# A change to a kernel

A Trainium2 kernel in raw Bass. Each change is traced through the code before it is run; then its result is given, and at the end why.

## The inputs

From the reference program:

~~~python
kernel_name = 'mk_flamingo_gated_d1_seqx_r2_d42bd2'
~~~

The reference program's inputs, by name, type and shape:

~~~text
x: float32 [8, 224, 512]
ctx_1024: float32 [8, 750, 512]
g_xattn: float32 [1]
g_ffn: float32 [1]
L0_xattn_Wq: float32 [512, 512]
L0_xattn_Wkv: float32 [512, 1024]
L0_xattn_Wout: float32 [512, 512]
L0_xattn_gm: float32 [512]
L0_xattn_bm: float32 [512]
L0_xattn_gl: float32 [512]
L0_xattn_bl: float32 [512]
L0_ffn_W_fc: float32 [2048, 512]
L0_ffn_W_proj: float32 [512, 2048]
~~~

## The kernel

This version passes the check below. Parts that the changes do not touch are left out, as marked.

~~~python
from contextlib import ExitStack
import concourse.bass as bass
from concourse import mybir
F32 = mybir.dt.float32
F32R = mybir.dt.float32r
BF16 = mybir.dt.bfloat16
ALU = mybir.AluOpType
ACT = mybir.ActivationFunctionType
AX = mybir.AxisListType
P = 128
EPS = 1e-5
LOWEST = -3.0e38
# ... lines 13 to 15 left out
def flamingo_block(nc, x, ctx_in, g_xattn, g_ffn, Wq, Wkv, Wout, gm, bm, gl, bl, WfcT, WprojT, out):
    B, L, D = x.shape
    T = ctx_in.shape[1]
    F = WfcT.shape[1]
    DH = 64
    HEADS = D // DH
    DC = D // P
    LT = L // 2
    CTX_TILES = 6
    CT = T // CTX_TILES
    TILES = CTX_TILES + 2
    KEYS = T + L
    HALF = (KEYS // 2 + 1) // 2 * 2
    XO = 2
    PAIRS = HEADS // 2
# ... lines 31 to 35 left out
    ROWS = [CT] * CTX_TILES + [LT] * 2
# ... lines 37 to 40 left out
    VF = 6
    VL = TILES - VF
    GROUP_AT = [0, 4 * CT, KEYS]
    PASSES = ((0, 0), (0, 1), (1, 0))
    TG = 512
# ... lines 46 to 61 left out
    with keep:
        def sb(stack, name, shape, dt=F32):
            return stack.enter_context(nc.sbuf_tensor(name, shape, dt))
        def sem(name):
            return keep.enter_context(nc.semaphore(name))
        ident = sb(keep, "ident", [P, P])
        ident_b = sb(keep, "ident_b", [P, P], BF16)
        ones = sb(keep, "ones", [P, DH])
        gate_in = sb(keep, "gate_in", [P, 2])
        gate = sb(keep, "gate", [P, 2])
# ... lines 72 to 85 left out
        score = keep.enter_context(nc.psum_tensor("score", [P, 4, 512], F32))
        work = [keep.enter_context(nc.psum_tensor(f"work{i}", [P, 512], F32)) for i in range(2)]
        maxes = keep.enter_context(nc.psum_tensor("maxes", [P, 512], F32))
        heads_out = keep.enter_context(nc.psum_tensor("heads_out", [P, 512], F32))
# ... lines 90 to 102 left out
        vals = sb(a, "vals", [P, TILES, D])
# ... lines 104 to 106 left out
        on32 = sb(a, "on32", [P, L])
        oT = sb(a, "oT", [P, 2, PAIRS, L], F32R)
        wo = sb(a, "wo", [P, 2, DC, D], F32R)
        xres = sb(a, "xres", [P, 2, D])
# ... lines 111 to 161 left out
        def kq_bank(c, u, first):
            return work[kq_index(c, u, first) % 2]
        def value_bank(t):
# ... lines 165 to 174 stand in the diff
        vec_in = sem("vec_in")
        vec_mm = sem("vec_mm")
# ... lines 177 to 213 left out
        kq_done = sem("kq_done")
        v_mm = sem("v_mm")
        v_done = sem("v_done")
# ... lines 217 to 231 left out
        last_sum = sem("last_sum")
        pv_mm = sem("pv_mm")
        pv_done = sem("pv_done")
        rden_done = sem("rden_done")
        on_done = sem("on_done")
        ohi_done = sem("ohi_done")
        o_done = sem("o_done")
        wo_mm = sem("wo_mm")
        x1_done = [sem(f"x1_done{i}") for i in range(2)]
# ... lines 241 to 285 left out
        NA = B
# ... lines 287 to 395 left out
        def _(pe):
            def product(bank, lhs, rhs, chunks, passes=PASSES):
                n = 0
                for i, j in passes:
                    for k in range(chunks):
                        mm = pe.matmul(bank, lhs(i, k), rhs(j, k), start=(n == 0),
                                       stop=(n == len(passes) * chunks - 1))
                        n += 1
                return mm
            def transposes(b, g, first=False):
                pe.wait_ge(ln_done, (b - 1) * TILES + 4 * (g + 1))
                for k in range(DC):
                    if g == 1:
                        pe.wait_ge(xlo_done, b * 2 * DC + (k + 1))
                    elif not first:
                        pe.wait_ge(top_done, b * PAIRS * FOLDS - FOLDS - (2 if k < 2 else 0))
                    for t in range(4 * g, 4 * g + 4):
                        at = AT[t] - GROUP_AT[g]
# ... lines 414 to 420 stand in the diff
                        pe.wait_ge(xlo_done, b * 2 * DC + (4, 8)[u])
                    n = kq_index(c, u, first)
                    if n == 8:
                        pe.wait_ge(v_done, b * VF + 5)
                    elif n == 9:
                        pe.wait_ge(v_lat, b * VL + 1)
                    elif n == 10:
# ... lines 428 to 433 stand in the diff
                    ends = XO if with_shift(c, u, first) else 0
                    lo, hi = ((XO - ends, XO + HALF), (XO + HALF, XO + KEYS), (XO + T, XO + KEYS + ends))[u]
                    product(bank[:, 0:hi - lo], lambda i, k: (wk if u < 2 else wq)[:, i, k, cols],
                            lambda i, k: xT[:, i, k, lo:hi], DC).then_inc(kq_mm, 1)
# ... lines 438 to 447 stand in the diff
                else:
                    pe.wait_ge(kq_done, b * 12 + 9)
                product(value_bank(t)[0:ROWS[t], :], lambda i, k: xT[:, i, k, XO + AT[t]:XO + AT[t] + ROWS[t]],
                        lambda i, k: wv[:, i, k, :], DC).then_inc(v_mm, 1)
            def scores(b, p, half, first=False, last=False):
                s = p % 2
                pe.wait_ge(kq_done, b * 12 + (3 * p + 3))
                n = b * PAIRS + p
                for k in (2 * half, 2 * half + 1):
# ... lines 457 to 466 left out
                    for t in (2 * k, 2 * k + 1):
                        for n_, (i, j) in enumerate(PASSES):
                            for e in range(2):
                                rows = slice(e * DH, (e + 1) * DH)
                                mm = pe.matmul(score[0:ROWS[t], 2 * (k % 2) + e, t % 2 * L:(t % 2 + 1) * L],
                                               kst[rows, s, i, AT[t]:AT[t] + ROWS[t]], qst[rows, s, j, :],
                                               start=(n_ == 0), stop=(n_ == 2))
                    mm.then_inc(s_mm, 1)
            def max_transposes(b, p):
                pe.wait_ge(rmax_done, b * PAIRS + (p + 1))
                pe.transpose(maxes[0:QB, 0:P], rmax[:, :], ident[:, :]).then_inc(mxT_mm, 1)
# ... lines 478 to 512 stand in the diff
                bank = z_bank(g, i)
                for k in range(DC):
                    mm = pe.transpose(bank[:, k * P:(k + 1) * P], zt[:, i, k * P:(k + 1) * P], ident[:, :])
                mm.then_inc(zt_mm, 1)
            def up(g, j, lo=0, hi=len(PASSES)):
                n = TOK[g]
# ... lines 519 to 525 stand in the diff
                    pe.wait_ge(relu_done, g * FC + (j - 1))
                pe.wait_ge(*lo_ready(PIECES.index(("up", j))))
                for m in range(lo, hi):
                    w, a_ = PASSES[m]
                    for k in range(DC):
                        mm = pe.matmul(up_bank(j)[:, 0:n], wf[:, w, j, k * P:(k + 1) * P], zT[:, a_, k, 0:n],
                                       start=(m == 0 and k == 0), stop=(m == len(PASSES) - 1 and k == DC - 1))
                if hi == len(PASSES):
                    mm.then_inc(up_mm, 1)
            def down(g, j, ds=range(DC)):
                n = TOK[g]
                pe.wait_ge(h_lo, g * FC + (j + 1))
                if j == 0 and ds[0] == 0:
                    pe.wait_ge(y_done, g * DC)
                pe.wait_ge(*lo_ready(PIECES.index(("down", j))))
                for d in ds:
                    for m, (w, a_) in enumerate(PASSES):
                        mm = pe.matmul(score[:, d, 0:n], wp[:, w, j, d * P:(d + 1) * P], h_part(g, j, a_)[:, 0:n],
                                       start=(j == 0 and m == 0), stop=(j == FC - 1 and m == 2))
                    if j == FC - 1:
# ... lines 546 to 598 stand in the diff
                max_rows(b, 1)
                keys_queries(b, 2, (2,))
# ... lines 601 to 636 stand in the diff
                product(heads_out[:, :], lambda i, k: offsets[:, i, k, at:at + P], lambda i, k: w[:, i, k, :], DC,
                        passes=((0, 0), (1, 0), (0, 1))).then_inc(ready, 1)
            def row_columns(ready, done):
                pe.wait_ge(ready, 1)
                for c in range(DC):
                    mm = pe.transpose(heads_out[:, c * P:(c + 1) * P], vrow[:, c * P:(c + 1) * P], ident[:, :])
                mm.then_inc(done, 1)
            def first_transposes(*ts):
                for t in ts:
# ... lines 646 to 651 left out
                    for k in range(DC):
                        if g == 1 and t == 4:
                            pe.wait_ge(xlo_done, k + 1)
                        mm = pe.transpose(score[:, k, at:at + ROWS[t]], xin[0:ROWS[t], t, k * P:(k + 1) * P],
# ... lines 656 to 661 left out
            def first_keys():
# ... lines 663 to 672 left out
                for k in range(DC):
                    pe.wait_ge(xlo_done, k + 1)
                    mm = pe.matmul(bank, wk[:, 0, k, 0:P], xT[:, 1, k, 0:XO + HALF], start=False, stop=(k == DC - 1))
# ... lines 676 to 691 left out
            pe.wait_ge(kq_done, 4)
# ... lines 693 to 695 left out
            scores(0, 0, 1)
            keys_queries(0, 2, (1,), first=True)
# ... lines 698 to 700 left out
            values(0, 0)
            row_columns(v_row, v_shift_mm)
            values(0, 1)
            pe.wait_ge(v_shift, 1)
            max_transposes(0, 0)
# ... lines 706 to 715 stand in the diff
                for i in range(NT[g]):
                    if i < 2:
                        pe.wait_ge(relu_done, g * FC - 1 + i)
                    elif g > 1:
                        pe.wait_ge(fin_done, T0[min(g - 1, SMALL - 1)])
                    group_transpose(g, i)
            def last_down(at, n, bank, back, after):
# ... lines 723 to 725 left out
                for j in range(FC):
                    for m, (w, a_) in enumerate(PASSES):
                        mm = pe.matmul(score[:, bank, 0:n], wp[:, w, j, d * P:(d + 1) * P],
                                       h_part(FINAL, j, a_)[:, at:at + n],
                                       start=(j == 0 and m == 0), stop=(j == FC - 1 and m == 2))
                    if j == FC - 1:
                        mm.then_inc(y_mm, 1)
                    if j == after:
                        unit_back(back)
            def spikes_back(g, *tiles):
# ... lines 736 to 739 left out
                for i in tiles:
# ... lines 741 to 743 left out
                    for k in range(DC):
                        mm = pe.transpose(bank[:, k * P:(k + 1) * P], spikes[:, k * n + i * P:k * n + (i + 1) * P],
                                          ident_b[:, :])
                    mm.then_inc(spkT_mm, 1)
            def unit_back(u):
# ... lines 749 to 751 left out
                last = spikes[:, d * TG + at:d * TG + at + n]
# ... lines 753 to 755 left out
                for i in range(n // P):
                    tile = slice(i * P, (i + 1) * P)
                    if u == 0:
                        mm = pe.transpose(bank[:, tile], last[:, tile], ident_b[:, :])
                    else:
                        for k in range(5):
                            mm = pe.matmul(bank[:, tile], step_spikes(u)[:, k, tile] if k < 4 else last[:, tile],
# ... lines 763 to 842 left out
        def _(act):
            def copy_scores(b, p, *steps, first=False):
                if not first and steps[0] == 0:
                    act.wait_ge(pv_mm, b * PAIRS + (p - 1))
                    act.wait_ge(dsum_done, b * PAIRS + (p - 1))
                for k in steps:
                    act.wait_ge(s_mm, (b * PAIRS + p) * STEPS_S + (k + 1))
                    r = ROWS[2 * k]
                    for e in range(2):
                        act.activation(probs[0:r, (2 * p + e) % 4, 2 * k * L:(2 * k + 2) * L],
                                       score[0:r, 2 * (k % 2) + e, 0:2 * L], ACT.Copy).then_inc(s_copied, 1)
            def exponentials(b, h):
                act.wait_ge(sub_done, b * HEADS + (h + 1))
                act.activation(probs[0:CT, h % 4, 0:CTX_TILES * L], probs[0:CT, h % 4, 0:CTX_TILES * L], ACT.Exp)
                act.activation(probs[0:LT, h % 4, CTX_TILES * L:], probs[0:LT, h % 4, CTX_TILES * L:],
                               ACT.Exp).then_inc(exp_done, 1)
# ... lines 859 to 883 left out
            def variances(b, g):
                act.wait_ge(mv_done, b * TILES + 4 * (g + 1))
                act.activation(nmu[:, 4 * g:4 * g + 4], mv[:, 4 * g:4 * g + 4, 0], ACT.Copy, scale=-1.0)
                if g == 0:
                    act.activation(ve[:, 0:4], mv[:, 0:4, 1], ACT.Identity, bias=eps[:, 0:1]).then_inc(ve_done, 1)
                else:
                    act.activation(ve[:, 4:6], mv[:, 4:6, 1], ACT.Identity, bias=eps[:, 0:1])
                    act.activation(ve[:, 6:8], mv[:, 6:8, 1], ACT.Identity, bias=eps[:, 1:2],
                                   scale=1.0 + EPS).then_inc(ve_done, 1)
            def layer_norm(b, g):
                act.wait_ge(rstd_done, (b - 1) * 2 + (g + 1))
                for t in range(4 * g, 4 * g + 4):
                    r = ROWS[t]
                    act.activation(xin[0:r, t, :], xin[0:r, t, :], ACT.Identity, bias=nmr[0:r, t:t + 1],
                                   scale=rstd[0:r, t:t + 1]).then_inc(ln_done, 1)
            def copy_values(b, *ts):
                act.wait_ge(pv_mm, b * PAIRS)
                for t in ts:
                    act.wait_ge(v_mm, b * TILES + (t + 1))
                    act.activation(vals[0:ROWS[t], t, :], value_bank(t)[0:ROWS[t], :], ACT.Copy).then_inc(v_done, 1)
# ... lines 904 to 917 left out
            def heads_hi(b, p):
                act.wait_ge(on_done, b * PAIRS + (p + 1))
                act.wait_ge(wo_mm, b * 2)
                act.activation(oT[:, 0, p, :], on32[:, :], ACT.Identity,
                               bias=shift[:, 2, p, 0:1]).then_inc(ohi_done, 1)
            def group_hi(g, *tiles):
                for i in tiles:
                    act.wait_ge(zt_mm, T0[g] + (i + 1))
                    act.activation(zT[:, 0, :, i * P:(i + 1) * P],
                                   z_bank(g, i).rearrange("p (k r) -> p k r", k=DC),
                                   ACT.Copy).then_inc(z_hi, 1)
            def split_weights(*pieces):
                for n in pieces:
                    act.wait_ge(fw_in[n % SLOTS], 16 * (n // SLOTS + 1))
                    act.activation(piece(n, 0), stage(n), ACT.Copy).then_inc(fw_hi, 1)
# ... lines 933 to 941 left out
            def relus(g, *js):
                n = TOK[g]
                for j in js:
                    act.wait_ge(up_mm, g * FC + (j + 1))
                    if j < 2:
                        act.wait_ge(h_hi, g * FC)
                    else:
                        act.wait_ge(h_hi, g * FC + (j - 1))
                    act.activation(relu[:, j % 2, 0:n], up_bank(j)[:, 0:n], ACT.Relu).then_inc(relu_done, 1)
            def squares(g, j):
# ... lines 952 to 957 left out
                elif g < FINAL:
# ... lines 959 to 986 stand in the diff
                squares(0, 0)
                exponentials(b, 6)
                relus(0, 2)
                split_weights(5)
                exponentials(b, 7)
                squares(0, 1)
                relus(0, 3)
                act.wait_ge(last_sum, 4)
                act.wait_ge(pv_done, NA * PAIRS - 1)
                split_weights(6)
                squares(0, 2)
                heads_hi(b, 2)
                relus(0, 4)
                heads_hi(b, 3)
                act.wait_ge(pv_done, NA * PAIRS)
                split_weights(7, 8, 9)
                squares(0, 3)
                relus(0, 5)
                split_weights(10, 11)
                squares(0, 4)
# ... lines 1007 to 1055 stand in the diff
                        act.wait_ge(wk_in[k // 2], 16)
                    else:
# ... lines 1058 to 1060 left out
            def take_row(ready, done):
                act.wait_ge(ready, 1)
                act.activation(vrow[:, :], heads_out[:, :], ACT.Copy).then_inc(done, 1)
# ... lines 1064 to 1068 left out
            act.dma_start(xin[EVEN:CT, 0:4, :], first_tiles(0, 4)[EVEN:CT]).then_inc(ends_in[0], 16)
# ... lines 1070 to 1110 left out
            act.activation(gate[:, :], gate_in[:, :], ACT.Tanh).then_inc(gate_half, 1)
            act.wait_ge(w_lo[2], DC)
            act.wait_ge(w_lo[3], DC)
            copy_values(0, 0)
            act.wait_ge(v_shift_mm, 1)
            act.activation(shift[:, 2, :, 0:1], heads_out[:, :].rearrange("p (c r) -> p c r", c=DC)[:, :, LT:LT + 1],
                           ACT.Copy).then_inc(v_shift, 1)
            copy_values(0, 1)
# ... lines 1119 to 1125 stand in the diff
            last_batch(NA - 1)
            def take_y(g):
# ... lines 1128 to 1131 left out
                for d in range(DC):
                    act.wait_ge(y_mm, g * DC + (d + 1))
                    act.activation(y_at(g)[:, d * n:(d + 1) * n], score[:, d, 0:n], ACT.Copy).then_inc(y_done, 1)
# ... lines 1135 to 1175 left out
        def _(dve):
            def folds(b, p, *steps):
                n = (b * PAIRS + p) * FOLDS
                for k in steps:
                    dve.wait_ge(s_copied, (b * PAIRS + p) * COPIES + (2 * k + 2))
                    r = ROWS[2 * k]
                    for e in range(2):
                        other = probs[0:r, (2 * p + e) % 4, 0:2 * L] if k == 1 else top[0:r, e, :]
                        if k > 1:
                            dve.wait_ge(top_done, n + (2 * k - 3 + e))
                        dve.tensor_tensor(top[0:r, e, :], score[0:r, 2 * (k % 2) + e, 0:2 * L], other,
                                          ALU.max).then_inc(top_done, 1)
            def maxima(b, p):
                n = b * PAIRS + p
                squares = maxes[:, 0:2 * L]
                dve.wait_ge(top_done, n * FOLDS + FOLDS)
                dve.tensor_tensor(mx[:, :, :], top[:, :, 0:L], top[:, :, L:2 * L], ALU.max).then_inc(mx_done, 1)
                dve.wait_ge(mx_done, n + 1)
                dve.transpose(squares, mx[:, :, :].rearrange("p e l -> p (e l)")).then_inc(mxs_done, 1)
                dve.wait_ge(mxs_done, n + 1)
                dve.tensor_reduce(rmax[:, :], squares.rearrange("p (j a) -> p j a", a=SQ), AX.X,
                                  ALU.max).then_inc(rmax_done, 1)
            def query_maxima(b, p):
                dve.wait_ge(mxT_mm, b * PAIRS + (p + 1))
                four = maxes[0:QB, 0:P].rearrange("p (o i a) -> p o a i", o=1, a=SQ).to_broadcast([QB, P // SQ, SQ, P // SQ])
                dve.tensor_reduce(qmax[0:QB, :].rearrange("p (o a) -> p o a", a=SQ), four, AX.X,
                                  ALU.max).then_inc(qmax_done, 1)
# ... lines 1203 to 1206 left out
            def subtract(b, h):
                if h % 2 == 0:
                    row_maxima(b, h // 2)
                    dve.wait_ge(mrow_done, b * PAIRS + (h // 2 + 1))
                e = h % 2
                v = probs[0:CT, h % 4, :].rearrange("p (t l) -> p t l", t=TILES)
                row = maxes[0:CT, e * L:(e + 1) * L].rearrange("p (o l) -> p o l", o=1)
                dve.tensor_tensor(v, v, row.to_broadcast([CT, TILES, L]), ALU.subtract).then_inc(sub_done, 1)
            def kq_lo_parts(b, c, *us, first=False):
                s = c % 2
                for u in us:
                    bank = kq_bank(c, u, first)
                    dve.wait_ge(kq_hi, b * 12 + (kq_index(c, u, first) + 1))
                    if u < 2:
                        parts = ((0, HALF, 0),) if u == 0 else ((HALF, T, 0), (T, KEYS, 1))
# ... lines 1222 to 1227 left out
                    else:
                        dve.scalar_tensor_tensor(qst[:, s, 1, :], bank[:, 0:L], shift[:, 1, c, 1:2],
                                                 qst[:, s, 0, :].bitcast(F32),
                                                 ALU.add, ALU.subtract).then_inc(kq_done, 1)
            def latent_values(b, t):
                dve.wait_ge(pv_mm, b * PAIRS)
                dve.wait_ge(v_mm, b * TILES + (t + 1))
                dve.tensor_tensor(vals[0:LT, t, :], value_bank(t)[0:LT, :], vrow[0:LT, :],
                                  ALU.add).then_inc(v_lat, 1)
            def last_sums(b):
                v = probs[:, 2:4, :]
                dve.wait_ge(exp_done, b * HEADS + HEADS)
                dve.tensor_tensor(top[0:CT], v[0:CT, :, 0:2 * L], v[0:CT, :, 2 * L:4 * L], ALU.add).then_inc(last_sum, 1)
                dve.wait_ge(last_sum, 1)
                dve.tensor_tensor(top[0:CT], top[0:CT], v[0:CT, :, 4 * L:6 * L], ALU.add).then_inc(last_sum, 1)
                dve.wait_ge(last_sum, 2)
                dve.tensor_tensor(top[0:LT], top[0:LT], v[0:LT, :, 6 * L:8 * L], ALU.add).then_inc(last_sum, 1)
# ... lines 1245 to 1258 stand in the diff
                                         oT[:, 0, p, :].bitcast(F32), ALU.add, ALU.subtract).then_inc(o_done, 1)
            def statistics(b, go):
                ts = range(4 * go, 4 * go + 4)
                for t in ts:
                    dve.wait_ge(x_in[t], b * 16)
                    dve.bn_stats(bn[0:ROWS[t], t, :], xin[0:ROWS[t], t, :]).then_inc(bn_done, 1)
                dve.wait_ge(bn_done, b * TILES + (ts[-1] + 1))
                dve.tensor_copy(tick[:, 0:1], halfneg[:, 0:1])
                for t in ts:
                    dve.bn_aggr(mv[0:ROWS[t], t, :], bn[0:ROWS[t], t, :]).then_inc(mv_done, 1)
            def first_statistics(i):
# ... lines 1270 to 1273 left out
                for t in ts:
                    dve.bn_stats(bn[0:ROWS[t], t, :], xin[0:ROWS[t], t, :]).then_inc(bn_done, 1)
# ... lines 1276 to 1287 left out
            def lo_chunks(b, g):
                for k in range(DC):
                    dve.wait_ge(xhi_done, b * 2 * DC + (g * DC + k + 1))
                    parts = ((0, 4 * CT, 0),) if g == 0 else ((4 * CT, T, 0), (T, KEYS, 2))
                    at = GROUP_AT[g]
                    for lo, hi, v in parts:
                        ins = dve.scalar_tensor_tensor(xT[:, 1, k, XO + lo:XO + hi], score[:, k, lo - at:hi - at],
                                                       gain[:, v, k:k + 1],
# ... lines 1296 to 1305 stand in the diff
                for i in range(NT[g]):
                    dve.bn_stats(bn[:, i, :], zt[:, i, :]).then_inc(g_bn, 1)
# ... lines 1308 to 1311 left out
            def group_lo(g, *tiles):
                for i in tiles:
                    dve.wait_ge(z_hi, T0[g] + (i + 1))
                    dve.tensor_tensor(zT[:, 1, :, i * P:(i + 1) * P],
                                      z_bank(g, i).rearrange("p (k r) -> p k r", k=DC),
                                      zT[:, 0, :, i * P:(i + 1) * P].bitcast(F32),
                                      ALU.subtract).then_inc(z_lo, 1)
            def split_weights(*pieces):
                for n in pieces:
                    dve.wait_ge(fw_hi, n + 1)
                    dve.tensor_tensor(piece(n, 1), stage(n), piece(n, 0).bitcast(F32),
                                      ALU.subtract).then_inc(fw_lo, 1)
            def h_lo_part(g, j):
                n = TOK[g]
                dve.wait_ge(h_done, g * FC + (j + 1))
                dve.wait_ge(h_hi, g * FC + (j + 1))
# ... lines 1328 to 1333 stand in the diff
                kq_lo_parts(b, 2, 2)
# ... lines 1335 to 1359 stand in the diff
                last_sums(b)
                normalise(b, 2)
# ... lines 1362 to 1432 stand in the diff
                    dve.scalar_tensor_tensor(w[:, 1, k, :], staged[i][:, k, :], QSCALE if i == 1 else 1.0,
                                             w[:, 0, k, :].bitcast(F32), ALU.mult, ALU.subtract).then_inc(w_lo[i], 1)
            dve.memset(ones[:, :], 1.0).then_inc(const_ready, 1)
# ... lines 1436 to 1442 left out
            for i in range(2):
                dve.tensor_copy(tick[:, 1 + i:2 + i], halfneg[:, 0:1]).then_inc(x1_done[i], 1)
# ... lines 1445 to 1464 left out
            dve.tensor_tensor(offsets[:, 1, :, 0:LT], dshift[:, :].rearrange("p (k o) -> p k o", o=1)
                              .to_broadcast([P, DC, LT]), offsets[:, 0, :, 0:LT].bitcast(F32),
                              ALU.subtract).then_inc(dshift_done, 1)
# ... lines 1468 to 1470 left out
            kq_lo_parts(0, 1, 2, first=True)
            folds(0, 0, 2, 3)
            kq_lo_parts(0, 2, 0, first=True)
            maxima(0, 0)
            kq_lo_parts(0, 2, 1, first=True)
            query_maxima(0, 0)
            subtract(0, 0)
            folds(0, 1, 1)
            subtract(0, 1)
# ... lines 1480 to 1490 stand in the diff
                if g < FINAL:
                    n = DC * TOK[g] // 2
# ... lines 1493 to 1736 left out
~~~

## The check

Each version is built for the chip and then run in the instruction-level simulator with its race detector on. The run must end, and the outputs must be finite and agree with the reference within bounds. A version can fail by a data race, a semaphore race, a deadlock, NaN or inf, wrong values, a read of memory that it has not written, or a refusal by the build. The simulator fills memory that was never written with NaN and refuses most reads of bytes that still belong to an earlier tile.

## Change 1, to the kernel above

~~~diff
--- before.py
+++ after.py
@@ -165,10 +165,16 @@
             return work[(t + t // VF) % 2]
         def tile_bank(t):
             return score[:, t % 4, :]
-        def out_bank(b, i):
-            return (heads_out, maxes)[i][:, :] if isinstance(b, int) else work[i][:, :]
+        def out_bank(i, last):
+            return (heads_out, maxes)[i][:, :] if last else work[i][:, :]
         def up_bank(j):
             return work[j % 2]
+        def attend_at(p):
+            return heads_out[:, p % 2 * L:p % 2 * L + L]
+        def totals_at(p, last):
+            if p == PAIRS - 1 and not last:
+                return heads_out[:, 0:L]
+            return maxes[:, p % 2 * L:p % 2 * L + L]
         ident_ready = sem("ident_ready")
         const_ready = sem("const_ready")
         small_in = sem("small_in")
@@ -414,7 +420,7 @@
                         mm = pe.transpose(score[:, k, at:at + ROWS[t]], xin[0:ROWS[t], t, k * P:(k + 1) * P],
                                           ident[0:ROWS[t], 0:ROWS[t]])
                     mm.then_inc(tr_done, 1)
-            def keys_queries(b, c, us=range(3), first=False):
+            def keys_queries(b, c, us=range(3), first=False, after_out=True):
                 cols = slice(c * P, (c + 1) * P)
                 for u in us:
                     if c == 0 and u < 2:
@@ -428,6 +434,8 @@
                         pe.wait_ge(v_lat, b * VL + 2)
                     elif n == 11:
                         pe.wait_ge(kq_done, b * 12 + 10)
+                    elif n < 2 and after_out:
+                        pe.wait_ge(x1_done[n], b)
                     elif n >= 2 or not first:
                         pe.wait_ge(kq_done, b * 12 + (n - 1))
                     bank = kq_bank(c, u, first)
@@ -438,10 +446,7 @@
             def values(b, t):
                 if t < 2:
                     pe.wait_ge(kq_done, b * 12 + (7 + t))
-                elif t < 4:
-                    pe.wait_ge(v_done, b * VF + (t - 1))
                 elif t < 6:
-                    pe.wait_ge(x1_done[t - 4], b + 1)
                     pe.wait_ge(v_done, b * VF + (t - 1))
                 elif t == 6:
                     pe.wait_ge(v_done, b * VF + 6)
@@ -478,35 +483,40 @@
             def max_rows(b, p):
                 pe.wait_ge(qmax_done, b * PAIRS + (p + 1))
                 pe.matmul(maxes[:, 2 * L:2 * L + QB], qmax[:, :], ident[:, 0:QB], start=True, stop=True).then_inc(mxb_mm, 1)
-            def attend(b, p, bank=heads_out):
+            def attend(b, p):
+                bank = attend_at(p)
                 pe.wait_ge(v_done, b * VF + VF)
-                if bank is heads_out:
-                    pe.wait_ge(on_done, b * PAIRS + p)
+                if p > 1 or not isinstance(b, int) or b > 0:
+                    pe.wait_ge(on_done, b * PAIRS + (p - 1))
                 pe.wait_ge(exp_done, b * HEADS + (2 * p + 2))
                 for t in range(TILES):
                     if t >= VF:
                         pe.wait_ge(v_lat, b * VL + (t - VF + 1))
                     for e in range(2):
                         h = 2 * p + e
-                        mm = pe.matmul(bank[e * DH:(e + 1) * DH, 0:L], vals[0:ROWS[t], t, h * DH:(h + 1) * DH],
+                        mm = pe.matmul(bank[e * DH:(e + 1) * DH, :], vals[0:ROWS[t], t, h * DH:(h + 1) * DH],
                                        probs[0:ROWS[t], h % 4, t * L:(t + 1) * L],
                                        start=(t == 0), stop=(t == TILES - 1))
                 mm.then_inc(pv_mm, 1)
-            def totals(b, p, bank=heads_out):
-                if bank is heads_out:
+            def totals(b, p, last=False):
+                bank = totals_at(p, last)
+                if p < PAIRS - 1 or not last:
                     pe.wait_ge(dsum_done, b * PAIRS + (p + 1))
                 else:
                     pe.wait_ge(last_sum, 4)
+                if p == PAIRS - 1 and not last:
+                    pe.wait_ge(on_done, b * PAIRS + p)
                 for e in range(2):
-                    mm = pe.matmul(bank[e * DH:(e + 1) * DH, L:2 * L], ones[0:CT, :],
+                    mm = pe.matmul(bank[e * DH:(e + 1) * DH, :], ones[0:CT, :],
                                    dsum[0:CT, (2 * p + e) % 4, :], start=True, stop=True)
                 mm.then_inc(pv_done, 1)
-            def out_projection(b, last):
-                pe.wait_ge(o_done, b * PAIRS + PAIRS)
-                for i in range(2):
+            def out_projection(b, *parts, last=False):
+                for i in parts:
+                    if i == 0:
+                        pe.wait_ge(o_done, b * PAIRS + PAIRS)
                     if not last:
-                        pe.wait_ge(v_done, b * VF + (VF + i + 3))
-                    product(out_bank(b, i)[0:LT, :], lambda m, p: oT[:, m, p, i * LT:(i + 1) * LT],
+                        pe.wait_ge(kq_done, b * 12 + (23 + i))
+                    product(out_bank(i, last)[0:LT, :], lambda m, p: oT[:, m, p, i * LT:(i + 1) * LT],
                             lambda k, p: wo[:, k, p, :], PAIRS).then_inc(wo_mm, 1)
             def group_transpose(g, i):
                 pe.wait_ge(z_done, T0[g] + (i + 1))
@@ -519,7 +529,7 @@
                 if lo > 0:
                     pass
                 elif g == 0 and j < 2:
-                    pe.wait_ge(kq_done, NA * 12 - 1 + j)
+                    pe.wait_ge(x1_done[j], NA)
                 elif j < 2:
                     pe.wait_ge(relu_done, g * FC)
                 else:
@@ -546,53 +556,8 @@
                         mm.then_inc(y_mm, 1)
                     elif d == DC - 1:
                         mm.then_inc(down_mm, 1)
-            def batch(b):
-                values(b, 4)
-                values(b, 5)
-                max_transposes(b, 1)
-                keys_queries(b, 2, (2,))
-                values(b, 6)
-                max_rows(b, 1)
-                values(b, 7)
-                attend(b, 0)
-                totals(b, 0)
-                scores(b, 2, 0)
-                keys_queries(b, 3, (0,))
-                scores(b, 2, 1)
-                keys_queries(b, 3, (1, 2))
-                transposes(b + 1, 0)
-                attend(b, 1)
-                max_transposes(b, 2)
-                transposes(b + 1, 1)
-                keys_queries(b + 1, 0, (0,))
-                max_rows(b, 2)
-                scores(b, 3, 0)
-                keys_queries(b + 1, 0, (1,))
-                scores(b, 3, 1)
-                totals(b, 1)
-                keys_queries(b + 1, 0, (2,))
-                keys_queries(b + 1, 1, (0,))
-                attend(b, 2)
-                keys_queries(b + 1, 1, (1,))
-                max_transposes(b, 3)
-                keys_queries(b + 1, 1, (2,))
-                max_rows(b, 3)
-                scores(b + 1, 0, 0)
-                totals(b, 2)
-                keys_queries(b + 1, 2, (0, 1))
-                scores(b + 1, 0, 1)
-                attend(b, 3)
-                values(b + 1, 0)
-                values(b + 1, 1)
-                max_transposes(b + 1, 0)
-                totals(b, 3)
-                scores(b + 1, 1, 0)
-                max_rows(b + 1, 0)
-                values(b + 1, 2)
-                values(b + 1, 3)
-                scores(b + 1, 1, 1)
-                out_projection(b, False)
-            def last_batch(b):
+            def batch(b, first=False):
+                values(b, 3)
                 values(b, 4)
                 max_transposes(b, 1)
                 values(b, 5)
@@ -601,36 +566,86 @@
                 values(b, 6)
                 values(b, 7)
                 attend(b, 0)
+                scores(b, 2, 0)
+                attend(b, 1)
                 totals(b, 0)
+                scores(b, 2, 1)
+                keys_queries(b, 3, (0,))
+                keys_queries(b, 3, (1,))
+                max_transposes(b, 2)
+                keys_queries(b, 3, (2,))
+                max_rows(b, 2)
+                transposes(b + 1, 0)
+                if not first:
+                    out_projection(b - 1, 0)
+                transposes(b + 1, 1)
+                if not first:
+                    out_projection(b - 1, 1)
+                scores(b, 3, 0)
+                attend(b, 2)
+                totals(b, 1)
+                scores(b, 3, 1)
+                keys_queries(b + 1, 0, (0,), after_out=not first)
+                keys_queries(b + 1, 0, (1,), after_out=not first)
+                max_transposes(b, 3)
+                keys_queries(b + 1, 0, (2,))
+                max_rows(b, 3)
+                keys_queries(b + 1, 1)
+                scores(b + 1, 0, 0)
+                attend(b, 3)
+                totals(b, 2)
+                scores(b + 1, 0, 1)
+                keys_queries(b + 1, 2, (0, 1))
+                max_transposes(b + 1, 0)
+                values(b + 1, 0)
+                max_rows(b + 1, 0)
+                values(b + 1, 1)
+                scores(b + 1, 1, 0)
+                totals(b, 3)
+                values(b + 1, 2)
+                scores(b + 1, 1, 1)
+            def last_batch(b):
+                values(b, 3)
+                values(b, 4)
+                max_transposes(b, 1)
+                values(b, 5)
+                max_rows(b, 1)
+                keys_queries(b, 2, (2,))
+                values(b, 6)
+                values(b, 7)
+                attend(b, 0)
                 scores(b, 2, 0)
+                attend(b, 1)
+                totals(b, 0)
+                scores(b, 2, 1)
                 keys_queries(b, 3, (0,))
-                scores(b, 2, 1)
-                keys_queries(b, 3, (1, 2))
+                keys_queries(b, 3, (1,))
+                max_transposes(b, 2)
+                keys_queries(b, 3, (2,))
+                max_rows(b, 2)
                 for i in range(4):
                     pe.wait_ge(top_done, (b * PAIRS + 2) * FOLDS + (4 if i < 2 else 6))
                     group_transpose(0, i)
-                max_transposes(b, 2)
-                attend(b, 1)
-                max_rows(b, 2)
+                out_projection(b - 1, 0, 1)
+                scores(b, 3, 0, last=True)
+                attend(b, 2)
                 totals(b, 1)
-                scores(b, 3, 0, last=True)
+                scores(b, 3, 1)
                 up(0, 0)
-                scores(b, 3, 1)
                 up(0, 1)
                 up(0, 2, 0, 2)
                 max_transposes(b, 3)
                 up(0, 2, 2, 3)
                 max_rows(b, 3)
-                attend(b, 2)
                 up(0, 3)
                 up(0, 4)
-                attend(b, 3, maxes)
+                attend(b, 3)
                 totals(b, 2)
-                totals(b, 3, maxes)
+                totals(b, 3, last=True)
                 up(0, 5)
                 pe.wait_ge(top_done, NA * PAIRS * FOLDS)
                 down(0, 0)
-                out_projection(b, True)
+                out_projection(b, 0, 1, last=True)
                 for j in range(1, UPS - LAG):
                     down(0, j)
             def row_product(w, at, ready):
@@ -706,10 +721,10 @@
             scores(0, 1, 0)
             max_rows(0, 0)
             values(0, 2)
-            values(0, 3)
             scores(0, 1, 1)
             pe.wait_ge(w_lo[3], DC)
-            with pe.Fori(0, NA - 1) as b:
+            batch(0, first=True)
+            with pe.Fori(1, NA - 1) as b:
                 batch(b)
             last_batch(NA - 1)
             def group_transposes(g):
@@ -959,28 +974,30 @@
                     act.wait_ge(down_mm, g * (FC - 1) + (j - 2))
                 act.activation(h_part(g, j, 0), relu[:, j % 2, 0:n], ACT.Square).then_inc(h_hi, 1)
             def last_batch(b):
+                copy_scores(b, 1, 2, 3)
                 copy_values(b, 3)
+                copy_values(b, 4)
                 exponentials(b, 1)
-                copy_values(b, 4, 5)
+                copy_values(b, 5)
                 kq_hi_parts(b, 2, 2)
                 group_variances(0)
                 exponentials(b, 2)
                 exponentials(b, 3)
                 group_norm(0)
                 copy_scores(b, 2, 0, 1)
-                kq_hi_parts(b, 3, 0)
                 copy_scores(b, 2, 2, 3)
-                kq_hi_parts(b, 3, 1, 2)
+                kq_hi_parts(b, 3, 0, 1, 2)
+                group_hi(0, 0, 1, 2, 3)
                 heads_hi(b, 0)
-                group_hi(0, 0, 1, 2, 3)
+                exponentials(b, 4)
                 split_weights(0)
+                exponentials(b, 5)
+                split_weights(1)
                 copy_scores(b, 3, 0, 1)
-                split_weights(1, 2)
-                relus(0, 0)
+                split_weights(2)
                 copy_scores(b, 3, 2, 3)
                 split_weights(3)
-                exponentials(b, 4)
-                exponentials(b, 5)
+                relus(0, 0)
                 heads_hi(b, 1)
                 split_weights(4)
                 relus(0, 1)
@@ -1007,49 +1024,45 @@
                 split_weights(12, 13)
                 squares(0, 5)
             def batch(b):
+                copy_scores(b, 1, 2, 3)
                 copy_values(b, 3)
+                copy_values(b, 4)
                 exponentials(b, 1)
-                copy_values(b, 4, 5)
+                copy_values(b, 5)
+                variances(b + 1, 0)
                 kq_hi_parts(b, 2, 2)
-                variances(b + 1, 0)
                 variances(b + 1, 1)
                 layer_norm(b + 1, 0)
                 exponentials(b, 2)
+                exponentials(b, 3)
                 copy_scores(b, 2, 0, 1)
-                exponentials(b, 3)
-                kq_hi_parts(b, 3, 0)
+                layer_norm(b + 1, 1)
+                copy_scores(b, 2, 2, 3)
+                kq_hi_parts(b, 3, 0, 1, 2)
+                hi_chunks(b + 1, 0, 0, 1, 2, 3)
+                exponentials(b, 4)
+                hi_chunks(b + 1, 1, 0, 1, 2, 3)
+                exponentials(b, 5)
                 heads_hi(b, 0)
-                copy_scores(b, 2, 2, 3)
-                layer_norm(b + 1, 1)
-                kq_hi_parts(b, 3, 1)
-                hi_chunks(b + 1, 0, 0)
-                kq_hi_parts(b, 3, 2)
-                hi_chunks(b + 1, 0, 1, 2, 3)
-                hi_chunks(b + 1, 1, 0, 1, 2, 3)
-                kq_hi_parts(b + 1, 0, 0)
                 copy_scores(b, 3, 0, 1)
-                exponentials(b, 4)
-                kq_hi_parts(b + 1, 0, 1)
-                copy_scores(b, 3, 2)
-                exponentials(b, 5)
-                copy_scores(b, 3, 3)
+                copy_scores(b, 3, 2, 3)
+                kq_hi_parts(b + 1, 0, 0, 1)
+                heads_hi(b, 1)
                 kq_hi_parts(b + 1, 0, 2)
-                heads_hi(b, 1)
-                kq_hi_parts(b + 1, 1, 0, 1, 2)
+                exponentials(b, 6)
+                kq_hi_parts(b + 1, 1, 0)
+                exponentials(b, 7)
+                kq_hi_parts(b + 1, 1, 1, 2)
                 copy_scores(b + 1, 0, 0, 1)
-                exponentials(b, 6)
-                exponentials(b, 7)
-                copy_scores(b + 1, 0, 2)
+                copy_scores(b + 1, 0, 2, 3)
                 kq_hi_parts(b + 1, 2, 0)
                 heads_hi(b, 2)
-                copy_scores(b + 1, 0, 3)
                 kq_hi_parts(b + 1, 2, 1)
                 copy_values(b + 1, 0, 1)
+                exponentials(b + 1, 0)
                 copy_scores(b + 1, 1, 0, 1)
                 heads_hi(b, 3)
                 copy_values(b + 1, 2)
-                exponentials(b + 1, 0)
-                copy_scores(b + 1, 1, 2, 3)
             def split_hi(i, w, *ks):
                 for k in ks:
                     if i == 0:
@@ -1119,7 +1132,6 @@
             copy_scores(0, 1, 0, 1, first=True)
             copy_values(0, 2)
             exponentials(0, 0)
-            copy_scores(0, 1, 2, 3, first=True)
             act.wait_ge(v_shift, 1)
             with act.Fori(0, NA - 1) as b:
                 batch(b)
@@ -1245,14 +1257,14 @@
                 dve.wait_ge(last_sum, 3)
                 dve.tensor_tensor(dsum[0:CT, 2:4, :], top[0:CT, :, 0:L], top[0:CT, :, L:2 * L],
                                   ALU.add).then_inc(last_sum, 1)
-            def normalise(b, p, bank=heads_out):
+            def normalise(b, p, last=False):
                 dve.wait_ge(pv_done, b * PAIRS + (p + 1))
                 n = b * PAIRS + p
                 if p > 0:
                     dve.wait_ge(o_done, n)
-                dve.reciprocal(on32[:, :], bank[:, L:2 * L]).then_inc(rden_done, 1)
+                dve.reciprocal(on32[:, :], totals_at(p, last)).then_inc(rden_done, 1)
                 dve.wait_ge(rden_done, n + 1)
-                dve.tensor_tensor(on32[:, :], bank[:, 0:L], on32[:, :], ALU.mult).then_inc(on_done, 1)
+                dve.tensor_tensor(on32[:, :], attend_at(p), on32[:, :], ALU.mult).then_inc(on_done, 1)
             def heads_lo(b, p):
                 dve.wait_ge(ohi_done, b * PAIRS + (p + 1))
                 dve.scalar_tensor_tensor(oT[:, 1, p, :], on32[:, :], shift[:, 2, p, 0:1],
@@ -1296,10 +1308,10 @@
                                                        xT[:, 0, k, XO + lo:XO + hi].bitcast(F32),
                                                        ALU.mult, ALU.subtract)
                     ins.then_inc(xlo_done, 1)
-            def gated_residual(b, i):
+            def gated_residual(b, i, last=False):
                 dve.wait_ge(wo_mm, b * 2 + (i + 1))
                 dve.wait_ge(res_in[i], b * 16 + 16)
-                dve.scalar_tensor_tensor(xres[0:LT, i, :], out_bank(b, i)[0:LT, :], gate[0:LT, 0:1],
+                dve.scalar_tensor_tensor(xres[0:LT, i, :], out_bank(i, last)[0:LT, :], gate[0:LT, 0:1],
                                          xres[0:LT, i, :], ALU.mult, ALU.add).then_inc(x1_done[i], 1)
             def group_moments(g):
                 dve.wait_ge(zt_in, g * 16 + 16)
@@ -1328,6 +1340,7 @@
                 dve.tensor_tensor(h_part(g, j, 1), h32[:, j % 2, 0:n], h_part(g, j, 0).bitcast(F32),
                                   ALU.subtract).then_inc(h_lo, 1)
             def last_batch(b):
+                maxima(b, 1)
                 query_maxima(b, 1)
                 group_moments(0)
                 subtract(b, 2)
@@ -1335,25 +1348,27 @@
                 subtract(b, 3)
                 latent_values(b, 6)
                 latent_values(b, 7)
+                folds(b, 2, 1)
                 normalise(b, 0)
-                folds(b, 2, 1)
-                kq_lo_parts(b, 3, 0)
                 folds(b, 2, 2, 3)
                 maxima(b, 2)
-                kq_lo_parts(b, 3, 1, 2)
+                kq_lo_parts(b, 3, 0, 1)
+                query_maxima(b, 2)
+                kq_lo_parts(b, 3, 2)
+                subtract(b, 4)
+                group_lo(0, 0, 1, 2, 3)
+                subtract(b, 5)
+                gated_residual(b - 1, 0)
+                gated_residual(b - 1, 1)
                 heads_lo(b, 0)
-                query_maxima(b, 2)
-                group_lo(0, 0, 1, 2, 3)
-                subtract(b, 4)
-                subtract(b, 5)
                 folds(b, 3, 1)
                 normalise(b, 1)
                 folds(b, 3, 2, 3)
                 maxima(b, 3)
+                heads_lo(b, 1)
                 query_maxima(b, 3)
                 split_weights(4)
                 subtract(b, 6)
-                heads_lo(b, 1)
                 subtract(b, 7)
                 h_lo_part(0, 0)
                 split_weights(5)
@@ -1362,71 +1377,70 @@
                 split_weights(6)
                 heads_lo(b, 2)
                 h_lo_part(0, 1)
-                normalise(b, 3, maxes)
+                normalise(b, 3, last=True)
                 heads_lo(b, 3)
                 h_lo_part(0, 2)
                 split_weights(7, 8, 9)
                 h_lo_part(0, 3)
-                gated_residual(b, 0)
+                gated_residual(b, 0, last=True)
                 split_weights(10, 11)
-                gated_residual(b, 1)
+                gated_residual(b, 1, last=True)
                 h_lo_part(0, 4)
                 split_weights(12, 13)
                 h_lo_part(0, 5)
-            def batch(b):
+            def batch(b, first=False):
+                maxima(b, 1)
                 statistics(b + 1, 0)
                 query_maxima(b, 1)
+                subtract(b, 2)
                 kq_lo_parts(b, 2, 2)
+                subtract(b, 3)
+                latent_values(b, 6)
+                latent_values(b, 7)
                 statistics(b + 1, 1)
-                latent_values(b, 6)
-                subtract(b, 2)
-                latent_values(b, 7)
-                subtract(b, 3)
+                folds(b, 2, 1)
                 normalise(b, 0)
-                folds(b, 2, 1)
-                heads_lo(b, 0)
-                kq_lo_parts(b, 3, 0)
                 folds(b, 2, 2, 3)
                 maxima(b, 2)
-                kq_lo_parts(b, 3, 1)
-                lo_chunks(b + 1, 0)
+                kq_lo_parts(b, 3, 0, 1)
                 query_maxima(b, 2)
                 kq_lo_parts(b, 3, 2)
+                subtract(b, 4)
+                lo_chunks(b + 1, 0)
+                subtract(b, 5)
+                if not first:
+                    gated_residual(b - 1, 0)
                 lo_chunks(b + 1, 1)
-                subtract(b, 4)
+                if not first:
+                    gated_residual(b - 1, 1)
+                heads_lo(b, 0)
+                folds(b, 3, 1)
+                normalise(b, 1)
+                folds(b, 3, 2, 3)
+                maxima(b, 3)
                 kq_lo_parts(b + 1, 0, 0)
-                folds(b, 3, 1)
-                subtract(b, 5)
+                heads_lo(b, 1)
                 kq_lo_parts(b + 1, 0, 1)
-                normalise(b, 1)
-                folds(b, 3, 2)
+                query_maxima(b, 3)
+                subtract(b, 6)
                 kq_lo_parts(b + 1, 0, 2)
-                folds(b, 3, 3)
-                maxima(b, 3)
                 kq_lo_parts(b + 1, 1, 0)
-                heads_lo(b, 1)
-                query_maxima(b, 3)
+                subtract(b, 7)
                 kq_lo_parts(b + 1, 1, 1, 2)
-                subtract(b, 6)
-                subtract(b, 7)
                 folds(b + 1, 0, 1)
                 normalise(b, 2)
-                folds(b + 1, 0, 2)
+                folds(b + 1, 0, 2, 3)
+                maxima(b + 1, 0)
                 kq_lo_parts(b + 1, 2, 0)
                 heads_lo(b, 2)
                 kq_lo_parts(b + 1, 2, 1)
-                folds(b + 1, 0, 3)
-                maxima(b + 1, 0)
                 query_maxima(b + 1, 0)
-                normalise(b, 3)
                 subtract(b + 1, 0)
                 folds(b + 1, 1, 1)
+                normalise(b, 3)
+                subtract(b + 1, 1)
                 heads_lo(b, 3)
-                subtract(b + 1, 1)
                 folds(b + 1, 1, 2, 3)
-                gated_residual(b, 0)
-                maxima(b + 1, 1)
-                gated_residual(b, 1)
             def split_lo(i, w, *ks):
                 for k in ks:
                     dve.wait_ge(w_hi, i * DC + (k + 1))
@@ -1480,11 +1494,11 @@
             dve.wait_ge(gate_half, 1)
             dve.tensor_scalar(gate[:, 1:2], gate[:, 1:2], 1.0 / STEPS, None, ALU.mult).then_inc(gate_ready, 1)
             folds(0, 1, 2, 3)
-            maxima(0, 1)
             dve.wait_ge(gate_ready, 1)
             dve.wait_ge(v_row, 1)
             dve.wait_ge(v_shift, 1)
-            with dve.Fori(0, NA - 1) as b:
+            batch(0, first=True)
+            with dve.Fori(1, NA - 1) as b:
                 batch(b)
             last_batch(NA - 1)
             def neuron_step(g, u, k):
~~~

### Trace

1. Hunks in order.
- `out_bank(i, last)` keys on a flag. `attend_at(p)` alternates halves of `heads_out`. `totals_at` gives halves of `maxes`, or `heads_out[:, 0:L]` for p = 3 outside the last batch.
- `keys_queries` gains `after_out` and a wait on `x1_done[n]`; `values` drops its x1 wait.
- `attend` and `totals` get new banks and waits, `out_projection` new waits; `up` waits on `x1_done[j]`.
- The PE, ACT and DVE `batch`/`last_batch` bodies are reordered. The out projection and residual of batch b-1 move into batch b.
- Batch 0 is peeled on PE and DVE. The ACT loop still starts at 0.
- `normalise` follows the new banks, `gated_residual` the new `out_bank`.

2. Peeling. Do the three engines do the same work in batch 0? The ACT preamble loses `copy_scores(0, 1, 2, 3)`, and its batch now opens with it. DVE loses `maxima(0, 1)`, PE loses `values(0, 3)`, and both are now first in their batch. `copy_scores` with `steps[0]` = 2 takes no pv wait, so `first` does not matter there. Counts match.

3. x1 counts. The two `tick` copies give each `x1_done[i]` a starting value of 1. In batch b the call `keys_queries(b + 1, 0, (0,))` waits for b+1, which is 1 plus residuals 0..b-1. `gated_residual(b - 1, 0)` supplies it earlier on DVE. With b = 0, `after_out` is false and the wait is `kq_done` >= 11, the reader of n = 10 in `work[0]`; n = 1 waits for 12. `up(0, j)` waits for NA = 1 + (NA-1). All counts are reachable.

4. The `work` banks. `out_projection(b - 1, i)` waits for `(b-1)*12 + 23 + i` = 12b+11+i. That covers n = 10 on bank 0 and n = 11 on bank 1. `values` t = 2..5 use banks 0,1,0,1 and wait for `v_done` 1,2,3,4, which is each bank's previous reader. t = 6 waits for 6, and t = 7 waits for kq n = 8. These banks are covered.

5. oT and on32. `heads_hi(b, 0)` waits for `wo_mm` >= 2b, so both late projections have read oT. Its ACT position is after `exponentials(b, 5)`. PE reaches `out_projection(b - 1, 1)` needing only `o_done` of batch b-1, kq 12 and transposes, so no circle forms. `normalise(b, 0)` follows `heads_lo(b-1, 3)` on DVE.

6. `heads_out` in the loop. `attend(b, 1)` waits for on 4b; it precedes `totals(b, 0)`, so `normalise(b, 0)` starts after it. `attend(b, 2)` waits for on 4b+1, and `attend(b, 3)` for 4b+2. `totals(b, 3)` overwrites half 0 after on 4b+3. Then `attend(b+1, 0)` waits only for on 4b+3, although `normalise(b, 3)` still reads this bank. Is anything else ordering it? It also waits for `exp_done` 8(b+1)+2, hence for `subtract(b + 1, 1)`. DVE issues that after `normalise(b, 3)`, and the PSUM page describes VectorE's queue as strict FIFO. The indirect chain closes it.

7. `maxes` in the loop, now shared with row maxima. `totals(b, 0)` follows `attend(b, 1)`, which needed exp 4, so subtracts 2 and 3 have finished with the rows. DVE runs `normalise(b, 0)` before `maxima(b, 2)`, and `max_transposes(b, 2)` needs that `rmax`. `totals(b, 1)` follows `attend(b, 2)` (exp 6, on 4b+1), and `normalise(b, 1)` precedes `maxima(b, 3)`. `totals(b, 2)` follows exp 8, and `normalise(b, 2)` precedes `maxima(b + 1, 0)`. No PE write meets a DVE read in the loop.

8. Waiting cycles in the middle batch. `max_transposes(b, 2)` needs folds 2 and 3, hence ACT `copy_scores(b, 2, 2, 3)`, hence `layer_norm(b + 1, 1)`, hence `statistics(b + 1, 1)`. DVE puts that after `latent_values(b, 7)`, which needs only `values(b, 7)` and kq 9. At the batch end, `normalise(b, 3)` needs `totals(b, 3)`, which PE issues before `scores(b + 1, 1, 1)`; folds step 1 precedes it on DVE. No cycle appears among PE, ACT and DVE.

9. DMA queues. `group_moments(0)` waits for `zt_in` before DVE reaches `gated_residual(b - 1, ...)` in the last batch. If the queue that loads zt first waits for x1 of batch NA-2, this stops. `statistics(b + 1, 0)` similarly precedes the late residual. The loading and storing lines, and the Pool sums, are left out, so neither question can be decided here.

10. `last_batch` on PE: `attend(b, 3)`, `totals(b, 2)`, `totals(b, 3, last=True)`. `totals_at(2, True)` is `maxes[:, 0:L]`; `totals_at(3, True)` is `maxes[:, L:2 * L]`. Both lie in the single 2 KiB bank `maxes`, across all four quadrants. The first call increments `pv_done` to 4b+3. DVE, after `last_sums(b)`, runs `normalise(b, 2)`: it waits for exactly 4b+3 and does `dve.reciprocal(on32[:, :], totals_at(p, last))`, a read of `maxes[:, 0:L]`.

11. Does the second totals wait for that read? Its waits are `pe.wait_ge(last_sum, 4)` and, only `if p == PAIRS - 1 and not last`, `on_done`. With `last=True` the `on_done` wait is skipped. `last_sum` reaches 4 before `normalise(b, 2)` on DVE, so it orders nothing after the reciprocal. DVE in turn waits for 4b+3, not for 4b+4. PE's write to columns L:2L and DVE's read of 0:L are therefore unordered in either direction. The bytes are disjoint, but the Trainium skill's PSUM page says a TensorE write and a VectorE access collide per bank and quadrant, even at different columns. In the old code `totals(b, 2)` was in `heads_out` and `totals(b, 3, maxes)` in `maxes`, so this pair never shared a bank.

12. Rest of the last batch. `attend(b, 3)` waits for on 4b+2 and is complete before `normalise(b, 2)`. `normalise(b, 3, last=True)` waits for 4b+4, so the values are right if no collision occurs. `out_projection(..., last=True)` waits for all of `o_done`, so `heads_out` and `maxes` are free. `up` on `work` waits for x1 NA. `out_projection(b - 1, 0, 1)` waits for kq 11 and 12. These close.

13. Weighing. The loop's bank discipline holds. The finding is the last batch's second totals, a PE write into `maxes` beside DVE's reciprocal from the same bank with no wait between them. It is present in every run as an unordered pair. A hang through the unseen DMA queues is possible but unshown. The forecast is a PSUM bank conflict; the main doubt is whether the checker counts disjoint columns.

Verdict before the run: it fails with a data race (chance of passing: 27 in 100).

### Result

The version failed with a data race.

~~~text
PsumBankConflict: PSUM bank conflict (core 0): DVE READ(maxes) and the earlier PE WRITE(maxes) both use PSUM bank 6, partitions 0-31, and nothing orders them: the earlier instruction is PE instruction #4639 and engine DVE is only synchronized with PE instructions through #4638.
Prior Instruction I-2553 :  PE Matmult wait:S[last_sum]>=4 out=[dt.float32@maxes_set+224:[[512, 64], [1, 224]]] in=[dt.float32@dsum_set+448:[[896, 125], [1, 224]], dt.float32@ones_set:[[64, 125], [1, 64]]] start_tensor_calc=True stop_tensor_calc=True tile_size=(128, 64) tile_position=(0, 0) 
Current Instruction I-6866 : DVE Reciprocal wait:S[o_done]>=30 out=[dt.float32@on32_set:[[224, 128], [1, 224]]] in=[dt.float32@maxes_set:[[512, 128], [1, 224]]]  update:S[rden_done]++1
~~~

## Trying a fix

Steps 10 and 11 found it: PE #4639 is the first matmul of `totals(b, 3, last=True)` at `maxes_set+224`, and the `o_done` >= 30 reciprocal is `normalise(b, 2)` with b = 7. The second totals must wait for `on_done` >= 31, which follows that read.

~~~diff
--- before.py
+++ after.py
@@ -505,5 +505,5 @@
                 else:
                     pe.wait_ge(last_sum, 4)
-                if p == PAIRS - 1 and not last:
+                if p == PAIRS - 1:
                     pe.wait_ge(on_done, b * PAIRS + p)
                 for e in range(2):
~~~

`normalise(b, 2)` raises `on_done` to 31 after its reciprocal, so the PE write now follows the read. It needs only `pv_done` 31, given by the preceding `totals(b, 2)`, and `o_done` 30, from `heads_lo(b, 1)` earlier on DVE, so no cycle forms. The loop waits stay as they were and ran clean. What remains is a fault hidden later, in the left-out queues or final groups. Chance of passing: 87 in 100.

The patched version passed the check.

The run confirms that `on_done` >= 31 orders the last totals after the reciprocal; it says nothing of a chip, where it was not run. The patch cures the race. It also holds the two matmuls of that call back until the multiply of `normalise(b, 2)`, which reads `heads_out` and not `maxes`; a wait for `rden_done` >= 31 would already follow the reciprocal. "must wait" is too strong: DVE could wait for `pv_done` 32 instead. "needs only" omits `rden_done` 31, which the same call's reciprocal supplies.

## Why change 1 failed

The deciding rule is bank times quadrant, stated by the PSUM page. Before the change the last two totals lay in different banks, so `last_sum` was enough for the second of them. By that page a chip would be harmed when the two overlap: disjoint columns still collide, with error 1004 and mostly wrong data for the reader (not run).

The trace in hindsight. The forecast was right, and step 11 decided it.

Step 8 is false in "needs only `values(b, 7)` and kq 9": `latent_values` also has `dve.wait_ge(pv_mm, b * PAIRS)`. That wait concerns the previous batch's attends, and the conclusion stands.

Step 5 is false in "needing only": to reach `out_projection(b - 1, 1)` PE also passes the `exp_done` wait of `attend(b, 1)`, the `dsum_done` wait of `totals(b, 0)` and the `qmax_done` wait of `max_rows(b, 2)`. In the printed order the exponentials of `attend(b, 1)` precede `heads_hi(b, 0)` on ACT, and `query_maxima(b, 2)` precedes `heads_lo(b, 0)` on DVE. The lines that raise `dsum_done` are left out; the patched version, with these waits unchanged, ran to its end.

The doubt in step 13 about disjoint columns is settled: they were reported as a conflict. Step 9 rested on left-out DMA and Pool lines. The patched version leaves those lines alone and passed, so the feared stop did not occur in the simulator.

To carry over. When results of successive pairs are placed in halves of one PSUM bank, check that the next PE write and the vector read that the previous `pv_done` released are ordered, one way or the other, wherever they touch the same quadrant. The PSUM page guards by bank and quadrant, so separate columns do not help.
